# A change to a kernel

A Trainium2 kernel in Tile. Each change is traced through the code before it is run; then its result is given, and at the end why.

## The inputs

From the reference program:

~~~python
kernel_name = 'mk_adj_preln_d2_adj_512_650f68'
~~~

The reference program's inputs, by name, type and shape:

~~~text
x: float32 [2708, 512]
adj: float32 [2708, 2708]
L0_gnn_W: float32 [8, 512, 64]
L0_gnn_b: float32 [8, 64]
L0_gnn_a_self: float32 [8, 64]
L0_gnn_a_neigh: float32 [8, 64]
L1_gnn_W1: float32 [512, 64]
L1_gnn_W2: float32 [64, 64]
L1_gnn_W3: float32 [512, 64]
L1_gnn_U1: float32 [2, 512, 512]
L1_gnn_U2: float32 [2, 512, 512]
L1_gnn_U3: float32 [2, 512, 512]
L1_gnn_gamma: float32 [512]
L1_gnn_beta: float32 [512]
~~~

## The kernel

This version passes the check below. Parts that the changes do not touch are left out, as marked.

~~~python
import math
from contextlib import ExitStack
import concourse.bass as bass
import concourse.tile as tile
from concourse import mybir
from concourse.masks import make_identity
from concourse._compat import with_exitstack
F32 = mybir.dt.float32
BF16 = mybir.dt.bfloat16
I32 = mybir.dt.int32
U8 = mybir.dt.uint8
F32R = mybir.dt.float32r
AF = mybir.ActivationFunctionType
OP = mybir.AluOpType
AX = mybir.AxisListType
PSUM = bass.MemoryType.PSUM
DRAM = bass.MemoryType.DRAM
PE = mybir.EngineType.PE
ACT = mybir.EngineType.Activation
DVE = mybir.EngineType.DVE
SP = mybir.EngineType.SP
P = 128
LEAKY_ALPHA = 0.2
LN_EPS = 1e-5
P_NUC = 0.9
X_LO = math.exp(-4.0)
X_HI = 1.003
BISECT_STEPS = 28
GUESS = ((0.715, -0.82, 0.4), (0.711, -0.798, 0.392))
ABOUT = ((0.88, 1.0, 1.12), (0.84, 0.93, 1.0, 1.07, 1.16))
LOOKS = ((0, 0), (0, 1))
CURVE = 0.4
CAP = 0.06
AIM = (4.0, 8.0)
ROUNDS = ((2, 2), (4, 3))
MORE_ROUNDS = 3
NEXT = (8, 16)
TINY = 2.0 ** -80
ROUND = 1.5 * 2.0 ** 23
# ... lines 40 to 59 left out
):
    nc = tc.nc
    N, D = x.shape
    H, _, DH = w_gat.shape
    DA = w1.shape[1]
    STEPS = u1.shape[0]
    assert D == H * DH == 512 and STEPS == 2 and DA == 64
    KD = D // P
    NT = -(-N // P)
    rows = [min(P, N - i * P) for i in range(NT)]
    cols = [slice(i * P, i * P + rows[i]) for i in range(NT)]
    NFULL = N // P
    NCH = -(-N // 512)
    CW = -(-(-(-N // NCH)) // 4) * 4
    chunks = [(c, min(c + CW, N)) for c in range(0, N, CW)]
    TG = 4
    tgroups = [list(range(g, min(g + TG, NT))) for g in range(0, NT, TG)]
    G = 2
    pairs = [list(range(g, min(g + G, NT))) for g in range(0, NT, G)]
    quads = [list(range(g, min(g + 2 * G, NT))) for g in range(0, NT, 2 * G)]
    dram = ctx.enter_context(tc.tile_pool(name="dram", bufs=1, space=DRAM))
    const = ctx.enter_context(tc.tile_pool(name="const", bufs=1))
    xb_d = dram.tile([N, D], F32, name="xb_d")
    va_d = dram.tile([N, D], F32, name="va_d")
    y_d = dram.tile([N, D], F32, name="y_d")
    kq_d = [dram.tile([P, 2, NT * P], F32, name=f"kq_d{s}") for s in range(STEPS)]
    s_d = dram.tile([NT * P, NT * P], F32, name="s_d")
    vhl_d = dram.tile([NT * P, 2, D], F32, name="vhl_d")
    fhl_d = dram.tile([NT * P, 2, D], F32, name="fhl_d")
    bhl_d = dram.tile([NT * P, 2, D], F32, name="bhl_d")
    tt_d = [dram.tile([P, KD, 2 * G * P], F32, name=f"tt_d{i}") for i in range(len(quads))]
    xa_d = dram.tile([N, D], F32, name="xa_d")
    en_d = dram.tile([H, N], F32, name="en_d")
    rank_d = dram.tile([NT * P], BF16, name="rank_d")
    ident = const.tile([P, P], F32, name="ident")
    make_identity(nc, ident)
    nhalf = const.tile([P, 1], F32, name="nhalf")
    nc.vector.memset(nhalf, -0.5)
    rsum = const.tile([P, NT], F32, name="rsum")
    csum = const.tile([P, NT], F32, name="csum")
    rinv = const.tile([P, NT], F32, name="rinv")
    cinv = const.tile([P, NT], F32, name="cinv")
    ratio = const.tile([P, NT], F32, name="ratio")
    def row_bcast(ap, n):
        return bass.AP(tensor=ap.tensor, offset=ap.offset, ap=[[0, P], [1, n]])
    def moments(pool, src, pr):
        st = pool.tile([P, 6], F32, name="ln_st")
        mv = pool.tile([P, 2], F32, name="ln_mv")
        rs = pool.tile([P, 1], F32, name="ln_rs")
        nc.vector.bn_stats(st[:pr], src)
        nc.vector.bn_aggr(mv[:pr], st[:pr])
        nc.gpsimd.tensor_scalar(rs[:pr], mv[:pr, 1:2], LN_EPS, None, op0=OP.add)
        nc.gpsimd.tensor_tensor(rs[:pr], rs[:pr], nhalf[:pr], OP.pow)
        return mv[:pr, 0:1], rs[:pr]
    def transposed(pool, psum, src, pr, name):
        pt = psum.tile([P, KD, P], F32, name="t")
        for k in range(KD):
            nc.tensor.transpose(pt[:, k, :pr], src[:pr, k * P:(k + 1) * P], ident[:pr, :pr])
        dst = pool.tile([P, KD, P], F32, name=name)
        nc.scalar.copy(dst[:, :, :pr], pt[:, :, :pr])
        return dst
    kw = const.tile([P, KD, 2 * DA], F32, name="kw")
    def project(pool, pk, v_t, t, s, bufs=None):
        pr = rows[t]
        for k in range(KD):
            nc.tensor.matmul(pk[:, :pr], lhsT=kw[:, k, :], rhs=v_t[:, k, :pr], start=(k == 0), stop=(k == KD - 1))
        big = pool.tile([P, P], F32, name="kq_b", bufs=bufs)
        hl = pool.tile([P, 2, P], F32, name="kq_hl", bufs=bufs)
# ... lines 128 to 136 left out
    def split_rows(pool, eng, x, t, to):
        pr = rows[t]
        hl = pool.tile([P, 2, D], F32, name="split_hl")
        if pr < P:
            nc.gpsimd.memset(hl, 0.0)
        nc.vector.tensor_scalar(hl[:pr, 0].bitcast(I32), x.bitcast(I32), -4096, None, op0=OP.bitwise_and)
        eng.tensor_tensor(hl[:pr, 1], x, hl[:pr, 0], op=OP.subtract)
        nc.gpsimd.dma_start(out=to[t * P:(t + 1) * P], in_=hl)
    C = 1.0 - LEAKY_ALPHA
    DV = DH + 1
    HG = 4
    hgroups = [list(range(g, min(g + HG, H))) for g in range(0, H, HG)]
    NB = -(-NT // TG)
# ... lines 150 to 153 left out
    with ExitStack() as l0:
        big = l0.enter_context(tc.tile_pool(name="l0", bufs=1))
        fw = big.tile([P, NT, H, DV], F32, name="fw")
        kk = big.tile([P, NT, H], F32, name="kk")
        b_b = big.tile([P, D], F32, name="b_b")
        fsum = big.tile([P, D], F32, name="fsum")
        lone = big.tile([P, NT], F32, name="lone")
        lone_n = big.tile([P, NT], F32, name="lone_n")
        cpart = big.tile([P, NT, len(tchunks)], F32, name="cpart")
        nc.sync.dma_start(out=b_b, in_=row_bcast(b_gat, D))
        beta_b = big.tile([P, D], F32, name="beta_b")
        nc.sync.dma_start(out=beta_b, in_=row_bcast(beta, D))
        with tc.tile_pool(name="l0w", bufs=1) as wp, tc.tile_pool(name="l0p", bufs=2) as pp, \
                tc.tile_pool(name="l0ps", bufs=2, space=PSUM) as ps:
            def cleared(t):
                pr = rows[t]
                xt = pp.tile([P, D], F32, name="xt", bufs=3)
                nc.sync.dma_start(out=xt[:pr], in_=x[cols[t], :])
                h = pp.tile([P, D], F32, name="h", bufs=3)
                mean, rs = moments(pp, xt[:pr], pr)
                nc.vector.tensor_scalar(h[:pr], xt[:pr], mean, rs, op0=OP.subtract, op1=OP.mult)
                nc.gpsimd.tensor_scalar(h[:pr], h[:pr], 0.0, None, op0=OP.max)
                return h
            hts = [cleared(t) for t in range(min(2, NT))]
            w_sb = wp.tile([P, KD, D], F32, name="w_sb")
# ... lines 179 to 183 left out
            wa = wp.tile([P, KD, 2 * H], F32, name="wa")
            for i, vec in enumerate((a_self, a_neigh)):
                v_b = pp.tile([P, D], F32, name="v_b")
                nc.sync.dma_start(out=v_b, in_=row_bcast(vec, D))
                for k in range(KD):
                    prod = pp.tile([P, D], F32, name="prod")
# ... lines 190 to 194 left out
            w1_sb = wp.tile([P, KD, DA], F32, name="w1_sb")
            w2_sb = wp.tile([DA, DA], F32, name="w2_sb")
            w1_t = wp.tile([DA, KD, P], F32, name="w1_t")
            nc.sync.dma_start(out=w1_sb, in_=w1.rearrange("(k p) a -> p k a", p=P))
            nc.sync.dma_start(out=w2_sb, in_=w2)
            pw_t = ps.tile([P, KD, P], F32, name="tp")[:DA]
# ... lines 201 to 203 left out
            pw = ps.tile([P, D], F32, name="pf")[:, :KD * DA].rearrange("p (k a) -> p k a", k=KD)
# ... lines 205 to 207 left out
            hs = wp.tile([P, KD, NT], F32, name="hs")
            for t in range(NT):
                pr = rows[t]
                h = hts[t]
                pt = ps.tile([P, KD, P], F32, name="tp")
                h_t = pp.tile([P, KD, P], F32, name="h_t")
# ... lines 214 to 220 left out
                pf = ps.tile([P, D], F32, name="pf")
                pe = ps.tile([P, 2 * H], F32, name="pe")
# ... lines 223 to 230 left out
                if t % TG == 0:
                    es = pp.tile([P, TG, H], F32, name="es")
# ... lines 233 to 235 left out
                if t % TG == TG - 1 or t == NT - 1:
                    pr_t = ps.tile([TG * H, P], F32, name="pr_t")
                    nc.tensor.transpose(pr_t, es.rearrange("p t h -> p (t h)"), ident)
                    r_t = pp.tile([TG * H, P], F32, name="r_t")
# ... lines 240 to 246 left out
            hsum = wp.tile([P, KD], F32, name="hsum")
            nc.vector.tensor_reduce(hsum, hs, axis=AX.X, op=OP.add)
            psum_f = ps.tile([P, D], F32, name="pf")
            for k in range(KD):
                hsum_b = pp.tile([P, P], F32, name="hsum_b")
# ... lines 252 to 255 left out
        adjp = l0.enter_context(tc.tile_pool(name="l0adj", bufs=2))
        rbp = l0.enter_context(tc.tile_pool(name="l0r", bufs=2))
        tp = l0.enter_context(tc.tile_pool(name="l0t", bufs=10))
        work = l0.enter_context(tc.tile_pool(name="l0work", bufs=2))
        small = l0.enter_context(tc.tile_pool(name="l0small", bufs=3))
        halves = l0.enter_context(tc.tile_pool(name="l0halves", bufs=1))
        ps_o = l0.enter_context(tc.tile_pool(name="l0pso", bufs=6, space=PSUM))
        ps_t = l0.enter_context(tc.tile_pool(name="l0pst", bufs=1, space=PSUM))
        def row_sums(t):
            pr = rows[t]
            arow = adjp.tile([P, N], F32, name="arow", bufs=1)
            nc.sync.dma_start(out=arow[:pr], in_=adj[cols[t], :])
            nc.scalar.activation(arow[:pr], arow[:pr], AF.Copy, accum_out=rsum[:pr, t:t + 1])
            nc.gpsimd.tensor_scalar(lone[:pr, t:t + 1], rsum[:pr, t:t + 1], 0.0, None, op0=OP.is_equal)
            nc.gpsimd.tensor_scalar(lone_n[:pr, t:t + 1], lone[:pr, t:t + 1], float(N), None, op0=OP.mult)
        def shares(grp, n0, cw):
            r_b = rbp.tile([P, HG, 512], F32, name="r_b")
            nc.sync.dma_start(
                out=r_b[:, :len(grp), :cw],
                in_=bass.AP(tensor=en_d.tensor, offset=en_d.offset + grp[0] * N + n0,
                            ap=[[0, P], [N, len(grp)], [1, cw]]))
            return r_b
        def finished(t, o_t, c0, bank, final):
# ... lines 279 to 281 left out
            def turned():
                xt = work.tile([P, D], F32, name="xt0", bufs=3)
                nc.sync.dma_start(out=xt[:pr], in_=x[cols[t], :])
                held.append(xt)
                for g, grp in enumerate(hgroups):
                    pn = bank(g)
                    pns.append(pn[:, :HG * DV].rearrange("p (h d) -> p h d", h=HG))
                    for i, hd in enumerate(grp):
                        nc.tensor.transpose(pns[g][:pr, i, :], o_t[:, hd, c0:c0 + pr], ident[:DV, :DV])
            def shared():
                den = small.tile([P, H], F32, name="den")
                rden = small.tile([P, H], F32, name="rden")
                o = work.tile([P, D], F32, name="o", bufs=3)
# ... lines 295 to 307 left out
            def normed():
                xt, o = held
                nc.vector.scalar_tensor_tensor(o[:pr], o[:pr], 0.0, xt[:pr], op0=OP.max, op1=OP.add)
                if final:
                    nc.vector.tensor_copy(xt[:pr], o[:pr])
                held.extend(moments(small, o[:pr], pr))
                if not final:
                    with_beta(o)
            def with_beta(o):
                xt = held[0]
                nc.gpsimd.tensor_add(xt[:pr], o[:pr], beta_b[:pr])
                nc.gpsimd.dma_start(out=xb_d[cols[t], :], in_=xt[:pr])
            def cleared():
                _, o, mean, rs = held
                v = work.tile([P, D], F32, name="v", bufs=3)
                held.append(v)
                nc.vector.tensor_scalar(o[:pr], o[:pr], mean, rs, op0=OP.subtract, op1=OP.mult)
                nc.scalar.activation(v[:pr], o[:pr], AF.Relu)
                nc.gpsimd.dma_start(out=va_d[cols[t], :], in_=v[:pr])
            def asked():
                v = held[4]
                pt = bank(0).rearrange("p (k d) -> p k d", k=KD)
                for k in range(KD):
                    nc.tensor.transpose(pt[:, k, :pr], v[:pr, k * P:(k + 1) * P], ident[:pr, :pr])
                v_t = work.tile([P, KD, P], F32, name="v_t", bufs=2)
                nc.scalar.copy(v_t[:, :, :pr], pt[:, :, :pr])
                if not final:
                    split_rows(halves, nc.gpsimd, v[:pr], t, vhl_d)
                project(halves, bank(1), v_t, t, 0, bufs=TG)
            def rest():
                split_rows(halves, nc.vector, held[4][:pr], t, vhl_d)
                with_beta(held[0])
            return [turned, shared, normed, cleared, asked] + [rest] * final
        later = {}
        for ci, tiles in enumerate(tchunks):
# ... lines 343 to 346 left out
            for t in range(NT):
                pr = rows[t]
                a_c.append(adjp.tile([P, 512], F32, name="a_c", bufs=NT + 2))
                nc.sync.dma_start(out=a_c[t][:pr, :cw], in_=adj_t[cols[t], n0:n1])
                s_c = small.tile([P, 512], F32R, name="s_c", bufs=4)
# ... lines 352 to 363 left out
            o_t = work.tile([DV, H, 512], F32, name="o_t", bufs=1)
            for grp, r_b in zip(hgroups, r_bs):
                po = [ps_o.tile([P, 512], F32, name="po")[:DV] for _ in grp]
                for t in range(NT):
                    pr = rows[t]
                    for i, hd in enumerate(grp):
                        e = tp.tile([P, 512], F32, name="e")
# ... lines 371 to 379 left out
            for i, t in enumerate(tiles):
                if final:
                    bank = lambda g: ps_o.tile([P, 512], F32, name="po")
                else:
                    bank = lambda g: ps_t.tile([P, 512], F32, name=f"pn{g}")
# ... lines 385 to 401 left out
    sides = const.tile([P, 2, G], F32, name="sides")
    nc.vector.memset(sides[:, 0], 0.0)
    nc.vector.memset(sides[:, 1], 1.0)
    powers = const.tile([P, STEPS, 2, G], F32, name="powers")
# ... lines 406 to 409 left out
    for s in range(STEPS):
        for k in set(LOOKS[s]):
            about[s, k] = const.tile([P, len(ABOUT[k]), G], F32, name=f"about{s}{k}")
            for j, m in enumerate(ABOUT[k]):
                nc.vector.memset(about[s, k][:, j], -(m * math.exp(GUESS[s][2])) ** 4)
    quarter = const.tile([P, max(len(a) for a in ABOUT), G], F32, name="quarter")
    nc.vector.memset(quarter, 0.25)
    weights = const.tile([P, G + 1], F32, name="weights")
    for i in range(G + 1):
        nc.vector.memset(weights[:, i:i + 1], float(1 << i))
    down = const.tile([P, 1], F32, name="down")
    below_d = const.tile([P, P], BF16, name="below_d")
    with tc.tile_pool(name="ramps", bufs=1) as pool:
        ones = pool.tile([P, P], F32, name="ones")
        across = pool.tile([P, P], F32, name="across")
# ... lines 425 to 428 left out
    MA = max(len(a) for a in ABOUT)
    class Logits:
        def __init__(self, pools, s, grp, keys, rank):
            self.pools, self.s, self.grp, self.keys, self.rank = pools, s, grp, keys, rank
            self.p = []
            self.first = grp is pairs[0]
            self.about = about[s, LOOKS[s][not self.first]]
            self.na = self.about.shape[1]
            self.quarter = quarter[:, :self.na]
        def queries(self):
            _, small, _ = self.pools
            self.q = []
            for t in self.grp:
                q = small.tile([P, 2, P], F32R, name="q_t", bufs=2 * G)
                for i in range(2):
                    nc.sync.dma_start(out=q[i * DA:(i + 1) * DA].bitcast(F32),
                                      in_=kq_d[self.s][DA:, :, t * P:(t + 1) * P])
                self.q.append(q)
        def products(self):
            wide, small, ps_l = self.pools
            for q, t in zip(self.q, self.grp):
                pr = rows[t]
                p = wide.tile([P, N], F32, name="p", bufs=4)
                for c0, c1 in chunks:
                    pl = ps_l.tile([P, 512], F32, name="t")
                    for i in range(2):
                        nc.tensor.matmul(pl[:, :c1 - c0], lhsT=q[:, i], rhs=self.keys[:, c0:c1],
                                         start=(i == 0), stop=(i == 1))
                    nc.scalar.copy(p[:pr, c0:c1], pl[:pr, :c1 - c0])
                self.p.append(p)
        def exp(self, looks=True):
            _, small, _ = self.pools
            gp = nc.gpsimd
            NA = self.na
            grp = self.grp
            self.sums = small.tile([P, 2, G], F32, name="sums")
            self.tot, self.half = self.sums[:, 0], self.sums[:, 1]
            self.pts = small.tile([P, MA, 3, G], F32, name="pts")[:, :NA]
            self.th = small.tile([P, MA, G], F32, name="th_a")[:, :NA]
            self.thr, self.top, self.cap = (small.tile([P, G], F32, name=n) for n in ("thr", "top", "cap"))
            self.nth = small.tile([P, MA, G], F32, name="nth", bufs=1)[:, :NA]
            self.above = small.tile([P, MA, G], F32, name="above", bufs=1)[:, :NA]
            self.signs = small.tile([P, MA, G], F32, name="signs", bufs=1)[:, :NA]
# ... lines 472 to 475 left out
            nmx = small.tile([P, 2, G], F32, name="nmx1")
# ... lines 477 to 479 left out
            def over(i, func, **kw):
                pr = rows[self.grp[i]]
                junk = small.tile([P, N], U8, name="junk_a", bufs=1)
                nc.scalar.activation(junk[:pr], self.p[i][:pr], func, **kw)
            def root(i, pr):
                nc.scalar.mul(nmx[:pr, 1, i:i + 1], nmx[:pr, 0, i:i + 1], 0.5)
                over(i, AF.Exp, scale=0.5, bias=nmx[:pr, 1, i:i + 1], accum_out=self.half[:pr, i:i + 1])
            def full(i, pr):
                nc.scalar.activation(self.p[i][:pr], self.p[i][:pr], AF.Exp, bias=nmx[:pr, 0, i:i + 1],
                                     accum_out=self.tot[:pr, i:i + 1])
            def points():
                x0 = small.tile([P, 2, G], F32, name="x0")
                gp.tensor_tensor(x0, self.sums, powers[:, self.s], op=OP.pow)
                gp.tensor_tensor(x0[:, 0], x0[:, 0], x0[:, 1], op=OP.mult)
                gp.tensor_tensor(self.nth, x0[:, 0].unsqueeze(1).to_broadcast([P, NA, G]), self.about, op=OP.mult)
                gp.tensor_scalar(self.nth, self.nth, -(X_LO * 1.2) ** 4, -0.9995 ** 4, op0=OP.min, op1=OP.max)
                gp.tensor_scalar(self.th, self.nth, -1.0, None, op0=OP.mult)
                gp.tensor_tensor(self.pts[:, :, 0], self.th, self.quarter, op=OP.pow)
                gp.tensor_scalar(self.thr, self.tot, P_NUC, None, op0=OP.mult)
                gp.tensor_scalar(self.top, self.tot, 1.0 + CURVE, None, op0=OP.mult)
                gp.tensor_scalar(self.cap, self.tot, CAP, None, op0=OP.mult)
            def masses():
                gp.tensor_scalar(self.signs, self.signs, 0.5, 0.5 * N, op0=OP.mult, op1=OP.add)
                gp.tensor_tensor(self.signs, self.signs, self.th, op=OP.mult)
                gp.tensor_tensor(self.pts[:, :, 2], self.signs, self.above, op=OP.add)
# ... lines 505 to 513 left out
                            def look(i=i, j=j, pr=rows[t], func=func, to=to):
                                over(i, func, bias=self.nth[:pr, j, i:i + 1], accum_out=to[:pr, j, i:i + 1])
# ... lines 516 to 518 left out
    class Opened:
        def __init__(self, lg, looked, junk):
# ... lines 521 to 524 left out
            def vec(name, *shape, dtype=F32):
                return small.tile([P, *shape, G], dtype, name=name, bufs=2)
# ... lines 527 to 536 left out
        def aim(self, dst, th):
            v, lg = nc.vector, self.lg
            v.scalar_tensor_tensor(dst, th, AIM[lg.s], lg.cap, op0=OP.mult, op1=OP.min)
            v.scalar_tensor_tensor(dst, lg.tot, 1.0 - P_NUC + CURVE, dst, op0=OP.mult, op1=OP.add)
            v.reciprocal(dst, dst)
        def mass(self, i, pr, th, dst):
            p = self.lg.p[i][:pr]
            nc.vector.scalar_tensor_tensor(self.junk_b[:pr], p, th, p, op0=OP.is_ge, op1=OP.mult, accum_out=dst)
        def ready(self):
            v, lg = nc.vector, self.lg
            if lg.ragged:
                v.memset(self.cur, 0.0)
            pg, NA = lg.pts[:, :, 1], lg.na
            v.tensor_tensor(pg, lg.top.unsqueeze(1).to_broadcast([P, NA, G]), lg.pts[:, :, 2], op=OP.subtract)
            self.aim(self.g0, lg.th[:, lg.na // 2])
# ... lines 552 to 570 left out
        def point(self, aims):
# ... lines 572 to 582 left out
            if aims:
                v.tensor_copy(fr, self.g0)
                self.aim(self.g0, th)
                v.tensor_tensor(fr, fr, self.g0, op=OP.subtract)
                v.tensor_tensor(ends[:, :, 1], ends[:, :, 1], fr.unsqueeze(1).to_broadcast([P, 2, G]), op=OP.add)
    def search(lg, o, junk, early, late, then=None):
        (wide, small, _), grp, ps_, tot, thr, s = lg.pools, lg.grp, lg.p, lg.tot, lg.thr, lg.s
        v = nc.vector
        nx = NEXT[s]
        begins = o is None
        if begins:
            o = Opened(lg, False, junk)
            for j in range(lg.na):
                for x in o.tiles:
                    o.mass(*x, lg.th[:x[1], j, x[0]:x[0] + 1], lg.pts[:x[1], j, 2, x[0]:x[0] + 1])
            o.ready()
            o.bracket()
        tiles, aim, mass = o.tiles, o.aim, o.mass
        ends, cur, th, g0, side, d, fr = o.ends, o.cur, o.th, o.g0, o.side, o.d, o.fr
        junk_b = o.junk_b
        keep = [wide.tile([P, N], F32, name="keep") for _ in tiles]
        def vec(name, *shape, dtype=F32):
            return small.tile([P, *shape, G], dtype, name=name, bufs=1)
        def rounds(n, aim_at=None):
            for it in range(n):
                if not (it == 0 and aim_at is not None and o.pointed):
                    o.point(it in (aim_at or ()))
                if begun:
                    begun.pop()()
                if it == 0 and s and aim_at is not None:
                    begun.append(early())
                for i, pr in tiles:
                    mass(i, pr, th[:pr, i:i + 1], cur[:pr, 2, i:i + 1])
                v.tensor_tensor(fr, lg.top, cur[:, 2], op=OP.subtract)
                v.reciprocal(fr, fr)
                v.tensor_tensor(cur[:, 1], fr, g0, op=OP.subtract)
                v.scalar_tensor_tensor(side, cur[:, 1].unsqueeze(1).to_broadcast([P, 2, G]), 0.0, sides,
                                       op0=OP.is_ge, op1=OP.not_equal)
                v.copy_predicated(ends, side.unsqueeze(2).to_broadcast([P, 2, 3, G]),
                                  cur.unsqueeze(1).to_broadcast([P, 2, 3, G]))
                if it == 0 and not s and aim_at is not None:
                    begun.append(early())
# ... lines 625 to 631 left out
        def choose():
            v.tensor_tensor(low, ends[:, 0, 2], thr, op=OP.is_lt)
            v.tensor_copy(kept[:, 0], ends[:, 1, 0])
            v.tensor_copy(kept[:, 1], ends[:, 1, 2])
            v.copy_predicated(kept[:, 0], low, ends[:, 0, 0])
            v.copy_predicated(kept[:, 1], low, ends[:, 0, 2])
            v.tensor_mul(th, kept[:, 0], kept[:, 0])
            v.tensor_mul(th, th, th)
        choose()
        vn = small.tile([P, G, nx], F32, name="vn", bufs=1)
        sn = small.tile([P, G, nx], F32, name="sn", bufs=1)
        left = vec("left")
        eighth = small.tile([P, G, nx // 8], F32, name="eighth", bufs=1)
        cut = vec("cut")
        den = small.tile([P, G], F32, name="den1")
# ... lines 647 to 651 left out
        flag = small.tile([P, 32], F32, name="flag", bufs=1)
        flag_t = small.tile([P, 32], F32, name="flag_t", bufs=1)
        code = small.tile([P, 1], F32, name="code", bufs=1)
        code_i = small.tile([P, 1], I32, name="code_i", bufs=1)
# ... lines 656 to 659 left out
        def kept_from(i, pr):
            v.scalar_tensor_tensor(keep[i][:pr], ps_[i][:pr], cut[:pr, i:i + 1], ps_[i][:pr],
                                   op0=OP.is_ge, op1=OP.mult, accum_out=den[:pr, i:i + 1])
        def kept_ranked(i, pr):
            v.tensor_scalar(junk_b[:pr], lg.rank[:pr], room[:pr, i:i + 1], TINY, op0=OP.is_ge, op1=OP.mult)
            v.scalar_tensor_tensor(junk_b[:pr], ps_[i][:pr], cut[:pr, i:i + 1], junk_b[:pr],
                                   op0=OP.subtract, op1=OP.is_ge)
            v.scalar_tensor_tensor(keep[i][:pr], junk_b[:pr], 1.0, ps_[i][:pr],
                                   op0=OP.mult, op1=OP.mult, accum_out=den[:pr, i:i + 1])
# ... lines 669 to 715 left out
        def finish(go):
# ... lines 717 to 728 left out
            rest = small.tile([P, G, nx], F32, name="rest", bufs=1)
# ... lines 730 to 821 left out
        rden = small.tile([P, G], F32, name="rden1")
        v.reciprocal(rden, den)
        return (keep, rden), nxt[0]
    big = ctx.enter_context(tc.tile_pool(name="big", bufs=1))
    va = big.tile([P, NT, D], F32, name="va")
    keys = big.tile([P, N], F32R, name="keys")
    for s in range(STEPS):
        last = s == STEPS - 1
        with ExitStack() as st:
            wide = st.enter_context(tc.tile_pool(name=f"s{s}wide", bufs=2, reuse_waits="tile"))
            sp = st.enter_context(tc.tile_pool(name=f"s{s}sp", bufs=4 if last else 3, reuse_waits="tile"))
            work = st.enter_context(tc.tile_pool(name=f"s{s}work", bufs=2, reuse_waits="tile"))
            up = st.enter_context(tc.tile_pool(name=f"s{s}u", bufs=2, reuse_waits="tile"))
            parts = None if last else st.enter_context(tc.tile_pool(name=f"s{s}parts", bufs=2, reuse_waits="tile"))
            small = st.enter_context(tc.tile_pool(name=f"s{s}small", bufs=2, reuse_waits="tile"))
            ps_t = st.enter_context(tc.tile_pool(name=f"s{s}pst", bufs=2, space=PSUM, reuse_waits="tile"))
            ps_a = st.enter_context(tc.tile_pool(name=f"s{s}psa", bufs=2, space=PSUM, reuse_waits="tile"))
            ps_s = st.enter_context(tc.tile_pool(name=f"s{s}pss", bufs=1, space=PSUM, reuse_waits="tile"))
# ... lines 840 to 843 left out
            if last:
                also = st.enter_context(tc.tile_pool(name="s1also", bufs=1))
            rank = also.tile([P, N], BF16, name="rank") if last else None
            def values():
                for t in range(NT):
                    nc.sync.dma_start(out=va[:rows[t], t, :], in_=(xa_d if last else va_d)[cols[t], :])
            if last:
                g_b = also.tile([P, D], F32, name="g_b")
                nc.sync.dma_start(out=g_b, in_=row_bcast(gamma, D))
            def part(half, b):
                if b // 2 >= len(quads):
                    return []
                quad = quads[b // 2]
                first = b % 2 == 0
                w = len(quad) * P
                hl_d = (fhl_d if first else bhl_d) if last else vhl_d
                steps = []
                def product(c):
                    if c == 0:
                        half[:] = [ps_s.tile([P, D], F32, name=f"q{i}") for i in range(len(quad) if last else KD)]
                    if c == NT // 4 and last and first:
                        across_t.append(work.tile([P, KD, 2 * G * P], F32, name="tt", bufs=1))
                        nc.sync.dma_start(out=across_t[-1][:, :, :w], in_=tt_d[b // 2][:, :, :w])
                    hl = sp.tile([P, 2, D], F32R, name="hl", bufs=3)
                    nc.sync.dma_start(out=hl.bitcast(F32), in_=hl_d[c * P:(c + 1) * P])
                    s_r = sp.tile([P, 2 * G * P], F32R, name="s_r")
                    nc.sync.dma_start(out=s_r[:, :w].bitcast(F32),
                                      in_=s_d[c * P:(c + 1) * P, quad[0] * P:quad[0] * P + w])
                    for j in range(len(half)):
                        for h in range(2):
                            if last:
                                nc.tensor.matmul(half[j], lhsT=s_r[:, j * P:(j + 1) * P], rhs=hl[:, h],
                                                 start=(c == 0 and h == 0), stop=(c == NT - 1 and h == 1))
                            else:
                                nc.tensor.matmul(half[j][:, :w], lhsT=hl[:, h, j * P:(j + 1) * P], rhs=s_r[:, :w],
                                                 start=(c == 0 and h == 0), stop=(c == NT - 1 and h == 1))
                def across():
                    tt = work.tile([P, KD, 2 * G * P], F32, name="tt", bufs=1)
                    for k in range(KD):
                        nc.scalar.copy(tt[:, k, :w], half[k][:, :w])
                    nc.gpsimd.dma_start(out=tt_d[b // 2][:, :, :w], in_=tt[:, :, :w])
                    across_t.append(tt)
                def through(u, k, start):
                    if start and k == 0:
                        half[:] = [ps_s.tile([P, D], F32, name=f"q{i}") for i in range(len(quad))]
                    u_k = up.tile([P, D], F32, name="u_k", bufs=2 if last else 3)
                    nc.sync.dma_start(out=u_k, in_=u[k * P:(k + 1) * P, :])
                    for j in range(len(quad)):
                        nc.tensor.matmul(half[j], lhsT=across_t[-1][:, k, j * P:(j + 1) * P], rhs=u_k,
                                         start=(start and k == 0), stop=(start and k == KD - 1))
                def scaled(inv, to, now):
                    paced(pending, len(pending))
                    for j, t in enumerate(quad):
                        pr = rows[t]
                        x = work.tile([P, D], F32, name="xe", bufs=4)
                        nc.scalar.activation(x[:pr], half[j][:pr], AF.Copy, scale=inv[:pr, t:t + 1])
                        pending.append(lambda x=x, t=t, pr=pr: split_rows(parts, nc.vector, x[:pr], t, to))
                    if now:
                        paced(pending, len(pending))
                def summed(j, inv):
                    t = quad[j]
                    pr = rows[t]
                    z = work.tile([P, D], F32, name="z", bufs=6)
                    nc.sync.dma_start(out=z[:pr], in_=y_d[cols[t], :])
                    x = work.tile([P, D], F32, name="xe", bufs=3)
                    nc.scalar.activation(x[:pr], half[j][:pr], AF.Copy, scale=inv[:pr, t:t + 1])
                    nc.gpsimd.tensor_tensor(z[:pr], z[:pr], x[:pr], op=OP.add)
                    if first:
                        nc.gpsimd.dma_start(out=y_d[cols[t], :], in_=z[:pr])
                    else:
                        spread_z[t] = z
                js = range(len(quad))
                if last:
                    u, inv = (u1[0], rinv) if first else (u2[0], cinv)
                    for c in range(NT):
                        k = KD - 1 - (NT - 1 - c) // 3
                        if k >= 0 and (NT - 1 - c) % 3 == 0:
                            steps.append(lambda k=k: through(u, k, False))
                        steps.append(lambda c=c: product(c))
                    steps += [lambda j=j: summed(j, inv) for j in js]
                    return steps
                if first:
                    return [lambda c=c: product(c) for c in range(NT)]
                steps.append(across)
                for u, inv, to, now in ((u1[1], rinv, fhl_d, b > 1), (u2[1], cinv, bhl_d, False)):
                    steps += [lambda k=k, u=u: through(u, k, True) for k in range(KD)]
                    steps.append(lambda inv=inv, to=to, now=now: scaled(inv, to, now))
                return steps
            across_t = []
            pending = []
            spread_z = {}
            stores = []
            def paced(steps, n):
                for step in steps[:n]:
                    step()
                del steps[:n]
            def attended(grp, keep, rden, fills, others, first=3):
                def turned(i, t, cs):
                    pr = rows[t]
                    pt = ps_t.tile([P, TG, P], F32, name="t")
                    at = work.tile([P, TG, P], F32, name="at")
                    for j, c in enumerate(cs):
                        nc.tensor.transpose(pt[:rows[c], j, :pr], keep[i][:pr, cols[c]], ident[:pr, :pr])
                    full = sum(rows[c] == P for c in cs)
                    for r, j0, j1 in ((P, 0, full), (rows[cs[-1]], full, len(cs))):
                        if j0 < j1:
                            nc.scalar.copy(at[:r, j0:j1, :pr], pt[:r, j0:j1, :pr])
                    return at
# ... lines 952 to 954 left out
                for n, (i, t, cs) in enumerate(steps):
                    pr = rows[t]
                    nxt = turned(*steps[n + 1]) if n + 1 < len(steps) else None
                    if n == 8:
                        paced(stores, len(stores))
                    if n >= first:
                        paced(fills, 1 + i if last else 1 if n > 8 else 2)
                    if cs[0] == 0:
                        pa = ps_a.tile([P, D], F32, name="a")
                    for j, c in enumerate(cs):
                        nc.tensor.matmul(pa[:pr], lhsT=at[:rows[c], j, :pr], rhs=va[:rows[c], c, :],
                                         start=(c == 0), stop=(c == NT - 1))
                    paced(others, 1 if not last else i)
                    if not last and i and cs[0] == TG:
                        out_[0] = transposed(up, ps_t, out_[0], rows[grp[0]], "v_t")
                    if cs[-1] == NT - 1:
                        x = work.tile([P, D], F32, name="yo" if last else "xa")
                        nc.scalar.activation(x[:pr], pa[:pr], AF.Copy, scale=rden[:pr, i:i + 1])
                        if last:
                            nc.gpsimd.tensor_tensor(x[:pr], x[:pr], spread_z.pop(t)[:pr], op=OP.add)
                        out_.append(x)
                    at = nxt
                    yield
                return out_
            def rest_of(work_):
                while True:
                    try:
                        next(work_)
                    except StopIteration as done_:
                        return done_.value
            def mixed(grp, xa, others, fills, final=False):
                if not final:
                    paced(others, 2)
                v_t = [xa[0] if len(grp) > 1 else transposed(up, ps_t, xa[0], rows[grp[0]], "v_t")]
                v_t += [transposed(up, ps_t, xa[i], rows[grp[i]], "v_t") for i in range(1, len(grp))]
                if final:
                    for i, t in enumerate(grp):
                        project(small, ps_t.tile([P, 512], F32, name="t"), v_t[i], t, s + 1)
                for n in (1, 0):
                    pz = [ps_a.tile([P, D], F32, name="a") for _ in grp]
                    for k in range(KD):
                        u_k = up.tile([P, D], F32, name="u_k", bufs=3)
# ... lines 997 to 1002 left out
                    for i, t in enumerate(grp):
                        pr = rows[t]
                        y = work.tile([P, D], F32, name="yo", bufs=4)
                        nc.scalar.copy(y[:pr], pz[i][:pr])
                        if n == 0:
                            nc.gpsimd.tensor_tensor(y[:pr], y[:pr], va[:pr, t, :], op=OP.add)
                        nc.gpsimd.dma_start(out=(xa_d if n else y_d)[cols[t], :], in_=y[:pr])
                    if n and not final:
                        for i, t in enumerate(grp):
                            project(small, ps_t.tile([P, 512], F32, name="t"), v_t[i], t, s + 1)
            def normed(t, y):
                pr = rows[t]
                mean, rs = moments(small, y[:pr], pr)
                xb = work.tile([P, D], F32, name="xw", bufs=2)
                nc.sync.dma_start(out=xb[:pr], in_=xb_d[cols[t], :])
                def rest():
                    nc.vector.scalar_tensor_tensor(y[:pr], y[:pr], mean, g_b[:pr], op0=OP.subtract, op1=OP.mult)
                    nc.vector.scalar_tensor_tensor(y[:pr], y[:pr], rs, xb[:pr], op0=OP.mult, op1=OP.add)
                    stores.append(lambda: nc.sync.dma_start(out=out[cols[t], :], in_=y[:pr]))
                return rest
            def ranks(junk):
                same = wide.tile([P, N], F32, name="keep")
                mask = wide.tile([P, N], F32, name="keep").bitcast(BF16)[:, :(NT + 1) * P]
                own = small.tile([P, NT], F32, name="own", bufs=1)
                rk = small.tile([P, NT], F32, name="rk", bufs=1)
                ramp = sp.tile([P, 2 * G * P], F32R, name="s_r")[:, :P]
                nc.vector.tensor_copy(ramp, down.to_broadcast([P, P]))
                nc.vector.memset(mask[:, :NT * P], 1.0)
                nc.vector.tensor_copy(mask[:, NT * P:], below_d)
                for c0, c1 in chunks:
                    pl = ps_t.tile([P, 512], F32, name="t")
                    nc.tensor.matmul(pl[:, :c1 - c0], lhsT=ramp, rhs=keys[:, c0:c1], start=True, stop=True)
                    nc.scalar.copy(same[:, c0:c1], pl[:, :c1 - c0])
                for cs in tgroups:
                    pt = ps_t.tile([P, TG, P], F32, name="t")
                    for j, c in enumerate(cs):
                        nc.tensor.transpose(pt[:rows[c], j], same[:, cols[c]], ident)
                    full = [c for c in cs if rows[c] == P]
                    for r, c0, c1 in ((P, cs[0], cs[0] + len(full)), (rows[cs[-1]], cs[0] + len(full), cs[-1] + 1)):
                        if c0 < c1:
                            nc.scalar.copy(own[:r, c0:c1], pt[:r, c0 - cs[0]:c1 - cs[0], 0])
                def counted(ts):
                    for t in ts:
                        pr = rows[t]
                        w = t * P + pr
                        o = (NT - t) * P
                        nc.vector.scalar_tensor_tensor(junk[:pr, :w], same[:pr, :w], own[:pr, t:t + 1],
                                                       mask[:pr, o:o + w], op0=OP.is_equal, op1=OP.mult,
                                                       accum_out=rk[:pr, t:t + 1])
                def spread():
                    pt = ps_t.tile([P, TG, P], F32, name="t")
                    nc.tensor.transpose(pt[:NT, 0], rk, ident)
                    rk_t = sp.tile([P, 2 * G * P], F32R, name="s_r").bitcast(BF16)[:NT, :P]
                    nc.scalar.copy(rk_t, pt[:NT, 0])
                    nc.sync.dma_start(out=rank_d.rearrange("(t p) -> t p", p=P), in_=rk_t)
                    nc.sync.dma_start(out=rank, in_=row_bcast(rank_d, N))
                nc.vector.memset(rk, 0.0)
                return lambda: counted(range(NT)), spread
            pools = (wide, small, ps_t)
            NP = len(pairs)
# ... lines 1063 to 1090 left out
                    def early(g=g):
                        if g + 2 < NP:
                            fills.extend(lg[g + 2].exp())
                        return lambda: paced(pending, len(pending))
                    def late(g=g):
                        if g >= 0:
                            mixed(pairs[g], rest_of(att), others, fills, g == NP - 1)
                            while others or fills:
                                paced(others, 2)
                                paced(fills, 1)
                            return
                        paced(others, 1)
                        paced(fills, 2 * G + 1)
                        while others:
                            paced(others, KD + 1)
                            paced(fills, G)
                        looks.extend(fills)
# ... lines 1108 to 1116 left out
            def last_step():
# ... lines 1118 to 1135 left out
                def early():
                    fills.extend(lg[1].exp())
                    return lambda: None
                def late():
                    paced(queue, 4)
                    paced(fills, 2 * G + 3)
                    paced(queue, block - 4)
                    paced(fills, 4)
                    paced(queue, 2 * G)
                    paced(fills, len(fills))
                    paced(queue, block)
                    paced(queue, 2 * G)
# ... lines 1148 to 1151 left out
                for g in range(NP):
                    fills = []
                    if g + 2 < NP:
                        lg[g + 2].products()
                    if g + 3 < NP:
                        lg[g + 3].queries()
                    norms = [normed(t, y) for t, y in done]
                    att = attended(pairs[g], *ready, fills, queue, 2)
                    def early(g=g):
                        if g + 2 < NP:
                            fills.extend(lg[g + 2].exp())
                        return lambda: [rest() for rest in norms]
                    def late(g=g):
                        done[:] = zip(pairs[g], rest_of(att))
                        for n in range(7):
                            paced(queue, 3)
                            paced(fills, 2)
                        paced(fills, len(fills))
                    if g + 1 < NP:
                        opened = Opened(lg[g + 1], True, junk)
                        opened.bracket()
                        ready, _ = search(lg[g + 1], opened, junk, early, late)
                    else:
                        for rest in norms:
                            rest()
# ... lines 1177 to 1180 left out
            with tc.manual_schedule(engines={PE, ACT, DVE, SP}):
                junk = wide.tile([P, -(-N // 4) * 2], F32, name="junk", bufs=1)
                last_step() if last else first_step()
_INS = ['x', 'adj', 'adj_t', 'L0_gnn_W', 'L0_gnn_b', 'L0_gnn_a_self', 'L0_gnn_a_neigh',
        'L1_gnn_W1', 'L1_gnn_W2', 'L1_gnn_W3', 'L1_gnn_U1', 'L1_gnn_U2', 'L1_gnn_U3',
        'L1_gnn_gamma', 'L1_gnn_beta']
_OUTS = [((2708, 512), 'float32')]
def kernel(**inputs):
# ... lines 1189 to 1195 left out
    for name in _INS:
# ... lines 1197 to 1199 left out
        args.append(nc.dram_tensor(f"in_{name}_dram", a.shape, _mybir.dt.from_np(a.dtype), kind="ExternalInput").ap())
    for i, (shape, dtype) in enumerate(_OUTS):
        dt = _mybir.dt.from_np(_np.dtype(dtype))
        args.append(nc.dram_tensor(f"out_{i}_dram", shape, dt, kind="ExternalOutput").ap())
# ... lines 1204 to 1209 left out
~~~

## The check

Each version is built for the chip and then run in the instruction-level simulator with its race detector on. The run must end, and the outputs must be finite and agree with the reference within bounds. A version can fail by a data race, a semaphore race, a deadlock, NaN or inf, wrong values, a read of memory that it has not written, or a refusal by the build. The simulator fills memory that was never written with NaN and refuses most reads of bytes that still belong to an earlier tile. Tile gives a tile its slot at its first write; tiles of one tag take their slots in the order in which the code first writes them, while other ready work may be reordered; a deadlock over slots is found when the kernel is built.

## Change 1, to the kernel above

~~~diff
--- before.py
+++ after.py
@@ -600,7 +600,7 @@
         tiles, aim, mass = o.tiles, o.aim, o.mass
         ends, cur, th, g0, side, d, fr = o.ends, o.cur, o.th, o.g0, o.side, o.d, o.fr
         junk_b = o.junk_b
-        keep = [wide.tile([P, N], F32, name="keep") for _ in tiles]
+        keep = [wide.tile([P, N], F32, name="keep", bufs=3 if s else 2) for _ in tiles]
         def vec(name, *shape, dtype=F32):
             return small.tile([P, *shape, G], dtype, name=name, bufs=1)
         def rounds(n, aim_at=None):
@@ -861,9 +861,6 @@
                 def product(c):
                     if c == 0:
                         half[:] = [ps_s.tile([P, D], F32, name=f"q{i}") for i in range(len(quad) if last else KD)]
-                    if c == NT // 4 and last and first:
-                        across_t.append(work.tile([P, KD, 2 * G * P], F32, name="tt", bufs=1))
-                        nc.sync.dma_start(out=across_t[-1][:, :, :w], in_=tt_d[b // 2][:, :, :w])
                     hl = sp.tile([P, 2, D], F32R, name="hl", bufs=3)
                     nc.sync.dma_start(out=hl.bitcast(F32), in_=hl_d[c * P:(c + 1) * P])
                     s_r = sp.tile([P, 2 * G * P], F32R, name="s_r")
@@ -888,8 +885,13 @@
                         half[:] = [ps_s.tile([P, D], F32, name=f"q{i}") for i in range(len(quad))]
                     u_k = up.tile([P, D], F32, name="u_k", bufs=2 if last else 3)
                     nc.sync.dma_start(out=u_k, in_=u[k * P:(k + 1) * P, :])
+                    if last:
+                        t_k = work.tile([P, 2 * G * P], F32, name="tk", bufs=2)
+                        nc.sync.dma_start(out=t_k[:, :w], in_=tt_d[b // 2][:, k, :w])
+                    else:
+                        t_k = across_t[-1][:, k]
                     for j in range(len(quad)):
-                        nc.tensor.matmul(half[j], lhsT=across_t[-1][:, k, j * P:(j + 1) * P], rhs=u_k,
+                        nc.tensor.matmul(half[j], lhsT=t_k[:, j * P:(j + 1) * P], rhs=u_k,
                                          start=(start and k == 0), stop=(start and k == KD - 1))
                 def scaled(inv, to, now):
                     paced(pending, len(pending))
@@ -903,15 +905,14 @@
                 def summed(j, inv):
                     t = quad[j]
                     pr = rows[t]
-                    z = work.tile([P, D], F32, name="z", bufs=6)
+                    z = work.tile([P, D], F32, name="z", bufs=3)
                     nc.sync.dma_start(out=z[:pr], in_=y_d[cols[t], :])
                     x = work.tile([P, D], F32, name="xe", bufs=3)
                     nc.scalar.activation(x[:pr], half[j][:pr], AF.Copy, scale=inv[:pr, t:t + 1])
                     nc.gpsimd.tensor_tensor(z[:pr], z[:pr], x[:pr], op=OP.add)
-                    if first:
-                        nc.gpsimd.dma_start(out=y_d[cols[t], :], in_=z[:pr])
-                    else:
-                        spread_z[t] = z
+                    nc.gpsimd.dma_start(out=y_d[cols[t], :], in_=z[:pr])
+                    if not first:
+                        whole.add(t)
                 js = range(len(quad))
                 if last:
                     u, inv = (u1[0], rinv) if first else (u2[0], cinv)
@@ -931,7 +932,7 @@
                 return steps
             across_t = []
             pending = []
-            spread_z = {}
+            whole = set()
             stores = []
             def paced(steps, n):
                 for step in steps[:n]:
@@ -958,20 +959,24 @@
                     if n == 8:
                         paced(stores, len(stores))
                     if n >= first:
-                        paced(fills, 1 + i if last else 1 if n > 8 else 2)
+                        paced(fills, 2 if last else 1 if n > 8 else 2)
                     if cs[0] == 0:
                         pa = ps_a.tile([P, D], F32, name="a")
                     for j, c in enumerate(cs):
                         nc.tensor.matmul(pa[:pr], lhsT=at[:rows[c], j, :pr], rhs=va[:rows[c], c, :],
                                          start=(c == 0), stop=(c == NT - 1))
-                    paced(others, 1 if not last else i)
+                    paced(others, 1 if not last else 2)
                     if not last and i and cs[0] == TG:
                         out_[0] = transposed(up, ps_t, out_[0], rows[grp[0]], "v_t")
                     if cs[-1] == NT - 1:
                         x = work.tile([P, D], F32, name="yo" if last else "xa")
                         nc.scalar.activation(x[:pr], pa[:pr], AF.Copy, scale=rden[:pr, i:i + 1])
                         if last:
-                            nc.gpsimd.tensor_tensor(x[:pr], x[:pr], spread_z.pop(t)[:pr], op=OP.add)
+                            while t not in whole:
+                                paced(others, 1)
+                            z = work.tile([P, D], F32, name="z", bufs=3)
+                            nc.sync.dma_start(out=z[:pr], in_=y_d[cols[t], :])
+                            nc.gpsimd.tensor_tensor(x[:pr], x[:pr], z[:pr], op=OP.add)
                         out_.append(x)
                     at = nxt
                     yield
@@ -1021,8 +1026,8 @@
                     stores.append(lambda: nc.sync.dma_start(out=out[cols[t], :], in_=y[:pr]))
                 return rest
             def ranks(junk):
-                same = wide.tile([P, N], F32, name="keep")
-                mask = wide.tile([P, N], F32, name="keep").bitcast(BF16)[:, :(NT + 1) * P]
+                same = wide.tile([P, N], F32, name="keep", bufs=3)
+                mask = wide.tile([P, N], F32, name="keep", bufs=3).bitcast(BF16)[:, :(NT + 1) * P]
                 own = small.tile([P, NT], F32, name="own", bufs=1)
                 rk = small.tile([P, NT], F32, name="rk", bufs=1)
                 ramp = sp.tile([P, 2 * G * P], F32R, name="s_r")[:, :P]
@@ -1163,8 +1168,8 @@
                         return lambda: [rest() for rest in norms]
                     def late(g=g):
                         done[:] = zip(pairs[g], rest_of(att))
-                        for n in range(7):
-                            paced(queue, 3)
+                        for n in range(3):
+                            paced(queue, 1)
                             paced(fills, 2)
                         paced(fills, len(fills))
                     if g + 1 < NP:
~~~

### Trace

**Step 1. The hunks.**
- H1, `search`: tag `keep` (SBUF, [128, 2708] fp32, 10832 B per partition) gets 3 slots in `s1wide`, 2 in `s0wide`.
- H2, `product`: the last step's load of `tt` (tag `tt`, 1 slot, 8192 B) from `tt_d` is removed.
- H3, `through`: new tag `tk` ([128, 512] fp32, 2048 B, 2 slots) in `s1work`, loaded per k from `tt_d[b // 2]`, used as `lhsT`.
- H4, `summed`: tag `z` 6 to 3 slots; both halves store to `y_d`; `whole.add(t)` replaces `spread_z`.
- H5: `whole = set()`.
- H6, `attended`: pacing of `fills` and `others` becomes 2 in the last step; `z` is reloaded from `y_d` after `while t not in whole`.
- H7, `ranks`: `same` and `mask` declared with `bufs=3`.
- H8, `late` in the loop of `last_step`: 7 × 3 queue steps become 3 × 1.

**Step 2. SBUF change in step s=1 (H1 to H4, H7).**
- `keep`: +10832, or +10880 if padded to 128 B.
- `tt`: −8192. `across` is appended only after the `if last: ... return steps` branch, so no printed line allocates `tt` in s=1 any more.
- `tk`: +4096. `z`: −3 × 2048 = −6144.
- Net: 10832 − 8192 + 4096 − 6144 = +592 B, +640 padded.
- s=0 keeps `keep` at 2, equal to the pool's `bufs=2`. Its footprint is unchanged.

**Step 3. Is s=1 near the limit?** The Trainium skill, SBUF — State Buffer, gives about 208 KiB usable per partition. Printed tiles before the change, in bytes:
- `big`: `va` 22 × 2048 = 45056, `keys` 10832. Sum 55888.
- `wide`: `p` 4 × 10832 = 43328, `keep` 21664, `junk` 1354 × 4 = 5416. Sum 70408.
- `sp`: `hl` 3 × 4096 = 12288, `s_r` 4 × 2048 = 8192. Sum 20480.
- `work`: `tt` 8192, `z` 12288, `xe` 6144, `at` 4096, `yo` 4096, `xw` 4096. Sum 38912.
- `up`: `u_k` 4096. `also`: `rank` 5416, `g_b` 2048. `small`: `q_t` 4096, `junk_a` 2708. Sum 18364.
- Total 204052. After the change 204644, leaving about 8,200 B.
- Against that stand the small vectors and constants: about twenty in `const` (`ident` 512, `below_d` 256), some fifty slots in `small`, several of them in left-out lines. At 32 to 128 B each, they take roughly 3 to 8 KB.
- The exact total cannot be formed. The margin is thin, and an overflow from +592 B is possible but not shown.

**Step 4. `tk`: writer, shape, legality.**
- `across` in s=0 writes `tt_d[b // 2][:, :, :w]` for every quad at odd b. The new read takes `[:, k, :w]`, inside those bytes. The removed load read the same region.
- NT = 22 and `quads` has five of 4 tiles and one of [20, 21], so w = 512 or 256. For the last quad j = 0, 1 reads `t_k[:, 0:128]` and `[128:256]`, both loaded.
- DMA: fp32 to fp32 on SP, 128 rows of w × 4 bytes. The matmul has fp32 `lhsT` in SBUF, [128, 128], and output [128, 512] fp32, one bank.
- k against c: `k = 3 − (21 − c) // 3` with `(21 − c) % 3 == 0` gives c = 12, 15, 18, 21 for k = 0..3. `half` was set at c = 0 and `start` is False, unchanged.
- Slots: `tk` for k = 2 waits on the matmuls of k = 0. Those are issued earlier on PE and need only earlier SP loads. No cycle.
- The second half (b odd) formerly reused `across_t[-1]` of the same quad; `tt_d[b // 2]` is that same data.

**Step 5. `y_d` round trip (H4, H6).**
- Chain per tile t: first-half load (SP), add (Pool), store (Pool queue); second-half load, add, store; reload in `attended` (SP).
- The Trainium skill, DMA: Bandwidth & Descriptors, warns that a DMA reading what another wrote needs the first one's completion semaphore. `y_d` is a tile of the `dram` pool, so Tile draws that edge from program order.
- Program order is secured by `while t not in whole: paced(others, 1)`: `whole.add(t)` runs after the store is traced.
- `whole` is rebuilt per s and filled only when `last`.
- Values: y + first + second, then added to x. This is the former sum.

**Step 6. Can the `z` slots deadlock at 3?**
- In `summed`, each `z` is released by its own store; in `attended`, by the Pool add.
- The fourth `z` load on SP waits on the store of the first. That store needs the Pool add, which needs `xe` from ACT, which needs the matmuls on `half[j]`, all issued earlier.
- In `attended`, `x` is written on ACT before the while loop. The queue steps forced there use `hl`, `s_r`, `u_k`, `tk`, `xe`, `z` and `q{i}`, never `yo`, `a` or `keep`.
- New `q{i}` banks wait on the ACT reads in the previous `summed`, issued earlier. No `z` is held across pairs now, so pressure on the tag falls.

**Step 7. Does the while loop end, and does the queue supply every tile?**
- A part has 22 products, 4 `through` and 4 `summed`, 30 steps (28 for the last quad). Two parts serve two pairs.
- `attended` has 2 × 6 groups per pair: 12 × 2 = 24 steps plus 3 in `late`, 27 per pair against 6 + 21 = 27 before. The rate is the same.
- Any shortfall against 30 is now drawn by the while loop. It spins only if `queue` lacks the second-half `summed` for t.
- The filling of `queue` is left out (`last_step`). The former `spread_z.pop(t)` required that same step to have run by that point, and the printed pacing only moves when steps run.

**Step 8. `fills` and `keep` order.**
- `att` is a generator; in printed code it advances in `late` through `rest_of`. `early` extends `fills` before that.
- `fills` is drained in list order, 2 per group from n ≥ 2, then fully by `paced(fills, len(fills))`. Only the interleave with the `at` copies on ACT changes, and Pool work in `points` and `masses` depends on earlier fills.
- `keep` with 3 slots: the pair g+1 takes the free slot, then the slot of pair g's tile 0, released by transposes traced earlier. More slots only loosen the waits.
- Printed s=1 declarations of `keep` all say 3. `ranks` uses `below_d` and `rank`, the latter present only when `last`. Its call and `bisect`, `ties`, `finish` are left out, so another `keep` declaration with a different count is not visible.

**Step 9. `yo` and `stores`.** The flush at `n == 8` precedes the `yo` write of tile 1 at n = 11, but tile 0 is written at n = 5. `yo` has 2 slots, so that write waits on a store. If the store were traced at n == 8 on SP, with ACT and PE blocked, only earlier SP entries matter.
- SP entries between n = 0 and 8 are new for tile 0: 2 queue steps per group, where `i` = 0 gave none.
- The `yo` write at n = 5 on ACT needs the slot of pair g−1's tile 0, freed by its store, traced at n = 8 on SP.

**Step 10. Following that wait.** Engines PE, ACT, DVE and SP keep program order under `manual_schedule`.
- Before: nothing on SP between n = 5 and the flush, so the store issued after DVE's `rest` and freed the slot.
- After: at n = 5 the `z` reload, then n = 6, 7 each add two products on SP, and n = 8 flushes.
- `hl` has 3 slots. Products A, B (n = 6) and C, D (n = 7): the load of D waits on the matmuls of A.
- On PE, A follows `turned(7)` and the group-6 matmuls. `at` for group 6 was copied on ACT at n = 5, before the `yo` write. `turned(7)` writes `ps_t` slot of group 5, whose copy was done at n = 4. `pa` takes the other `a` slot. So A runs, D loads, the flush issues, and the slot frees.
- If A or B is a `through` or `summed`, fewer `hl` slots are needed, but a `summed` load after n = 5 is different: the reload at n = 5 holds a `z` until the Pool add, which needs the blocked `yo` write. Pool's add then also blocks later Pool work.
- Four steps at n = 6, 7 that are all `summed` take three more `z`; the third needs the slot of the reload or of an ACT-blocked `summed`. That closes a cycle SP → `z` → `yo` → store → SP.
- Also a `product(0)` after blocked `summed` steps stalls PE only, which is harmless until `hl` runs out.
- Phase: the while loop at n = 5 of an even pair ends just after second-half `summed(0)`, if the queue is behind (27 < 30 per pair makes it fall behind). The next steps at n = 6, 7 are `summed(1)`, `(2)`, `(3)`. With the reload that is four live `z` on three slots, all behind the blocked ACT write.

**Step 11. Weighing.** Data, shapes and DRAM order hold. The space overflow is possible, unproven. The slot cycle of step 10 follows from printed lines once the queue lags: the `z` load of `summed(3)` on SP waits for a slot freed only after the `yo` write, which waits for a store queued behind it on SP. The queue's starting lead is in left-out lines. The forecast is a deadlock found at build.

Verdict before the run: it deadlocks (chance of passing: 33 in 100).

### Result

The version deadlocked.

~~~text
DeadlockException: Deadlock detected!
Tile yo_30228 (needed by I-30229, InstActivation from kernel.py::973) is waiting for a slot of tag 'yo' (without tag= or offset=, a tile's tag is its name) of pool 's1work' (bufs=2); all of that tag's slots are held by yo_28876, yo_29112.
Tile z_30276 (needed by I-30277, InstDMACopy from kernel.py::909) is waiting for a slot of tag 'z' (without tag= or offset=, a tile's tag is its name) of pool 's1work' (bufs=3); all of that tag's slots are held by z_30230, z_30249, z_30255.
If the tiles on a line above must be live at the same time, raise bufs= for their tag or give some of them another tag.
  line 1209, in kernel: with _tile.TileContext(nc) as tc:
~~~

## Trying a fix

Step 10 found this cycle: `yo_30228` lacks a slot while `yo_28876` and `yo_29112` await stores queued behind the load of `z_30276`; `z_30230`, `z_30249` and `z_30255` fill tag `z`. The stores must be traced before the blocked write; more `z` slots would only postpone the wait.

~~~diff
--- before.py
+++ after.py
@@ -970,4 +970,5 @@
                         out_[0] = transposed(up, ps_t, out_[0], rows[grp[0]], "v_t")
                     if cs[-1] == NT - 1:
+                        paced(stores, len(stores))
                         x = work.tile([P, D], F32, name="yo" if last else "xa")
                         nc.scalar.activation(x[:pr], pa[:pr], AF.Copy, scale=rden[:pr, i:i + 1])
~~~

With both output stores on SP before the `yo` write of tile 0, that write waits only for work traced earlier, so the later `z` loads cannot close the cycle. The flush at `n == 8` stays for anything appended later. No space is added. The risks are that left-out lines might advance `att` to tile 0 before the `rest` calls fill `stores`, and that a space overflow still hides behind the deadlock; both look smaller than the gain. Chance of passing: 80 in 100.

The patched version passed the check.

The run confirms that with the stores traced before the `yo` write the build orders every instruction and the outputs agree; the patched version was not run on a chip. The patch cures the fault. It keeps the whole change and gives up the chance that SP issues the `z` reload of n = 5 and the loads of n = 6 and 7 before those stores. The try's "more `z` slots would only postpone the wait" is false: enough slots for the loads before the flush would break this cycle.

## Why change 1 failed

The deciding rule comes from the code: under `tc.manual_schedule(engines={PE, ACT, DVE, SP})` the instruction that frees a slot cannot stand, on its own engine's queue, behind an instruction that waits on that slot directly or through other waits.

The passing kernel has the same `n == 8`. There `z` had 6 slots, no reload existed, and n = 6, 7 ran one queue step each.

On a chip. The build stops while the instructions are being ordered, so no program exists and nothing reaches a chip.

The trace in hindsight. Steps 9 and 10 decided it.

- Step 6, "pressure on the tag falls": false; four `z` contend for 3 slots. Step 10 overturned it. Its "all issued earlier" for the fourth `z` load is true but not enough: the `xe` write on ACT stands behind the `yo` write, which waits on a store traced later.
- Step 10, "Before: nothing on SP between n = 5 and the flush": false; `paced(others, i)` with i = 1 ran two queue steps, at n = 6 and 7.
- Step 10, "Four steps at n = 6, 7 that are all `summed` take three more `z`": false; four would take four, and with the reload three are enough to close the cycle.
- Step 3, "At 32 to 128 B each": false for `kw` in `const`, which takes 2048 B and is in neither the sum nor the named exceptions.
- Step 10, phase from "the while loop at n = 5": `yo_30228`, `I-30229`, `z_30230` are consecutive, so the loop likely drew 0 steps; the loop did not set the phase at this point, and what did is not shown.
- Step 10, "Pool's add then also blocks later Pool work": unsupported; Pool is not among the engines of `manual_schedule`, and the `summed` adds wait on their `xe` writes on ACT.

Steps 7, 9 and 10 rested on left-out lines (`steps`, the filling of `queue`). The patched version has the same tiles and passed, so the overflow feared in step 3 is absent.

To carry over. When a change cuts a tag's `bufs` or moves loads in a manually ordered section, find each write that waits on a deferred store and count the slots taken on the store's queue between that write and the store. If those tiles are freed only after the waiting write and outnumber the slots, the order has a cycle.
